# A change to a kernel

A Trainium2 kernel in raw Bass. Each change is traced through the code before it is run; then its result is given, and at the end why.

## The inputs

The reference program's inputs, by name, type and shape:

~~~text
x: float32 [3125, 256]
src: int32 [100000]
dst: int32 [100000]
edge_attr_32: float32 [100000, 32]
edge_type_3: int32 [100000]
L0_gnn_W_layer: float32 [256, 256]
L0_gnn_b_layer: float32 [256]
L0_gnn_w_a1: float32 [1, 256]
L0_gnn_b_a1: float32 [1]
L0_gnn_w_a2: float32 [1, 256]
L0_gnn_b_a2: float32 [1]
L0_ffn_attention_mask: float32 [8, 1, 1, 256]
L0_ffn_wr: float32 [256, 1]
L0_ffn_br: float32 [1]
L0_ffn_w1: float32 [256, 1024]
L0_ffn_b1: float32 [1024]
L0_ffn_w2: float32 [1024, 256]
L0_ffn_b2: float32 [256]
L1_gnn_weights: float32 [3, 3, 256, 256]
L1_gnn_roots: float32 [3, 256, 256]
L1_gnn_biases: float32 [3, 256]
L1_gnn_edge_w: float32 [32, 256]
L1_gnn_edge_b: float32 [256]
L1_ffn_Wr: float32 [256, 8]
L1_ffn_br: float32 [8]
L1_ffn_W1: float32 [8, 256, 512]
L1_ffn_b1: float32 [8, 512]
L1_ffn_W2: float32 [8, 512, 256]
L1_ffn_b2: float32 [8, 256]
L1_ffn_gamma: float32 [256]
L1_ffn_beta: float32 [256]
~~~

## The kernel

This version passes the check below. Parts that the changes do not touch are left out, as marked.

~~~python
import math
from contextlib import ExitStack
import concourse.bass as bass
from concourse import mybir
FP32 = mybir.dt.float32
BF16 = mybir.dt.bfloat16
FP16 = mybir.dt.float16
INT32 = mybir.dt.int32
ALU = mybir.AluOpType
ACT = mybir.ActivationFunctionType
X_AXIS = mybir.AxisListType.X
ds = bass.ds
P = 128
N = 3125
D = 256
NT = -(-N // P)
NP_ = NT * P
LAST = N - (NT - 1) * P
E = 100000
EP, EC = 125, 800
# ... lines 21 to 33 left out
XG = 4
# ... lines 35 to 41 left out
W_SRC, W_SEG = 32, 33
RW = 34
# ... lines 44 to 46 left out
def build(nc, t, out):
    ctx = ExitStack()
    with ctx:
# ... lines 50 to 52 left out
        def S(name):
            if name not in sems:
                sems[name] = ctx.enter_context(nc.semaphore(name))
            return sems[name]
# ... lines 57 to 62 left out
        def landed_before(l, h):
            return (64 * turns_G(h) if h < 5 else 0) + l * 64 * ((TB // 4 - h + XG - 1) // XG)
# ... lines 65 to 76 left out
            def did(self, ins):
                ins.then_inc(S(self.name), 1)
                self.n += 1
# ... lines 80 to 97 left out
        sort_mem = sb("sort_mem", [P, 7 * EC])
        keyA, keyB = (sort_mem[:EP, k * EC // 2:(k + 1) * EC // 2].bitcast(BF16) for k in range(2))
        dstm, segp = (sort_mem[:EP, (1 + k) * EC:(2 + k) * EC] for k in range(2))
        itemB = sort_mem[:EP, 3 * EC:5 * EC].rearrange("p (c e) -> p c e", c=2)
        tileA = sort_mem[:EP, 5 * EC:6 * EC]
        addrB = sort_mem[:, 6 * EC:7 * EC].bitcast(INT32)
        winpA, winpB = sb("winpA", [1, TA // 4], INT32), sb("winpB", [1, TB // 4], INT32)
# ... lines 105 to 120 left out
        raw = [acc_mem[:EP, k * EC:(k + 1) * EC].bitcast(INT32) for k in range(5)]
# ... lines 122 to 135 left out
        fill = acc_mem[:, o:o + 8 * RW]; o += 8 * RW
# ... lines 137 to 143 left out
        sent_at = acc_mem[:EP, o:o + SENT].bitcast(INT32); o += SENT
# ... lines 145 to 150 left out
        erec_mem = xnt_mem[:EP, o:o + 40 * RW]; o += 40 * RW
# ... lines 152 to 155 left out
        slot_i, row_i = (xnt_mem[:EP, o + k * 20:o + (k + 1) * 20].bitcast(INT32) for k in range(2)); o += 40
# ... lines 157 to 174 left out
        gidx = z(3136, 20, INT32).rearrange("p (h k) -> p h k", h=5)
# ... lines 176 to 186 left out
        stB = sort_mem[:, 0:80 * RW].rearrange("p (u c w) -> p u c w", u=4, c=20)
        stB_i = sort_mem[:, 80 * RW:80 * RW + 80].bitcast(INT32).rearrange("p (u c) -> p u c", u=4)
        assert 80 * RW + 80 <= 6 * EC
# ... lines 190 to 196 left out
        w_row = acc_mem[:, 0:NP_]
        o = NP_
# ... lines 199 to 201 left out
        seen = acc_mem[:, o:o + NP_ // 2].bitcast(BF16); o += NP_ // 2
        ycol = acc_mem[:, o:o + 2 * D].rearrange("p (h d) -> p h d", h=2); o += 2 * D
        assert o <= acc_end
        xt = xt_mem[:, 0:2 * NP_].rearrange("p (k n) -> p k n", k=2)
# ... lines 206 to 214 left out
        rec_mem = [x_mem[:, 16 * D + k * 4 * RW:16 * D + (k + 1) * 4 * RW] for k in range(TURN)]
        rec, reci = ([(m_ if dt == FP32 else m_.bitcast(dt)).rearrange("p (k w) -> p k w", k=4) for m_ in rec_mem]
                     for dt in (FP32, INT32))
# ... lines 218 to 227 left out
        winB = sort_mem[0:1, 16 * D:16 * D + TB].bitcast(INT32)
        winB4 = winB.rearrange("p (a b) -> p a b", b=4)
        xg = [m_[:, k * 4 * D:(k + 1) * 4 * D].rearrange("p (k d) -> p k d", k=4)
              for m_ in (sort_mem,) for k in range(XG)]
        ew = [x_mem[:, k * 4 * D:(k + 1) * 4 * D].rearrange("p (k d) -> p k d", k=4) for k in range(EW)]
        turned = sort_mem[:, 0:8 * D].rearrange("p (h n) -> p h n", h=2)
        flat = sort_mem[:, 8 * D:16 * D].rearrange("p (h m d) -> p h m d", h=2, m=4)
# ... lines 235 to 238 left out
        recB_d = dram("recB_d", [P * TB, RW])
        recA_d = dram("recA_d", [P * TA, 2])
        edge_d = dram("edge_d", [EP, EC * RW])
        h_d = dram("h_d", [NP_, HC])
        pay_d = dram("pay_d", [P, TA * HC])
        x_d = dram("x_d", [NP_, D])
        ew_d = dram("ew_d", [P, TB * D])
        x2_d = dram("x2_d", [NP_, D])
        tok_d = dram("tok_d", [1, NP_])
# ... lines 248 to 259 left out
        def _(sp):
# ... lines 261 to 278 left out
            for q in range(0, TB // 8, 27):
                n = min(27, TB // 8 - q)
                sp.dma_start(rows8[:, q:q + n, :], fill.rearrange("p (a c) -> p a c", a=1).broadcast_to([P, n, 8 * RW]))\
# ... lines 282 to 299 left out
            def stage_edges(n):
                for u in range(4):
# ... lines 302 to 305 left out
                    sp.dma_start(stB[:EP, u, :, :].rearrange("p c w -> p (c w)"),
                                 edge_d[:, ds(i * 20 * RW, 20 * RW)]).then_inc(S(f"fed{4 + u}"), 16)
# ... lines 308 to 324 left out
            for l in range(LAYERS):
# ... lines 326 to 332 left out
                if l == 0:
                    sp.wait_ge(S("edge_w_ready"), 1)
                    sp.wait_ge(S("x2_moved"), 16)
                def feed(Q):
                    h = Q % TURN
                    if Q >= TURN:
                        if l == 0:
                            sp.wait_ge(S("attr_packed"), Q - TURN + 1)
                        x_ = (Q - TURN) % XG
                        sp.wait_ge(S(f"landed{x_}"), landed_before(l, x_) + (Q - TURN) // XG * 64 + 64)
                        sp.wait_ge(S("seg_ready"), l * QB + Q - TURN + 1)
                    sp.dma_start(rec[h].rearrange("p k w -> p (k w)"),
                                 recs[:, Q * 4 * RW:(Q + 1) * 4 * RW]).then_inc(S(f"fed{h}"), 16)
                def store_ew(Q):
                    sp.wait_ge(S("ew_copied"), 2 * Q + 2)
                    sp.dma_start(ew_d[:, Q * 4 * D:(Q + 1) * 4 * D], ew[Q % EW].rearrange("p k d -> p (k d)"))\
                        .then_inc(S(f"ew_moved{Q % EW}"), 16)
                def load_ew(Q):
                    if Q < EW:
                        sp.wait_ge(S(f"ew_moved{Q}"), kept_before(l, Q))
                    sp.wait_ge(S("multiplied"), l * 2 * QB + max(0, 2 * Q - 2 * EW + 2))
                    sp.dma_start(ew[Q % EW].rearrange("p k d -> p (k d)"), ew_d[:, Q * 4 * D:(Q + 1) * 4 * D])\
                        .then_inc(S(f"ew_moved{Q % EW}"), 16)
                lag = LAG if l == 0 else EW
                for Q in range(QB + lag):
                    if Q < QB:
                        feed(Q)
                    if Q >= lag and l == 0:
                        store_ew(Q - lag)
                    elif Q >= lag:
                        load_ew(Q - lag)
            sp.wait_ge(S("multiplied"), LAYERS * 2 * QB)
            sp.wait_ge(S("seg_ready"), LAYERS * QB)
            sp.wait_ge(S("rec_turned"), QB)
            sp.dma_start(x_sb, x2_d.rearrange("(t p) d -> p t d", p=P)).then_inc(S("x2_moved"), 16)
            sp.wait_ge(S("x3_ready"), 1)
            sp.dma_start(wr_sb, t["L1_ffn_Wr"].rearrange("(k p) e -> p k e", p=P)).then_inc(S("gate_w_loaded"), 16)
            sp.dma_start(gate[0:1, 0:8], t["L1_ffn_br"].rearrange("(a e) -> a e", a=1)).then_inc(S("gate_w_loaded"), 16)
            for k, name in ((2, "L1_ffn_gamma"), (3, "L1_ffn_beta")):
                sp.dma_start(vecs[:, k, :], t[name].rearrange("(a d) -> a d", a=1).broadcast_to([P, D]))\
                    .then_inc(S("norm_w_loaded"), 16)
            sp.wait_ge(S("chosen"), 1)
            for c in range(2):
                e = sp.value_load(gate[0:1, 62 + c:63 + c].bitcast(INT32), min_val=0, max_val=NE - 1)
                sp.dma_start(w1_sb[:, :, c * FE:(c + 1) * FE],
                             t["L1_ffn_W1"][ds(e, 1), :, :].rearrange("e (k p) f -> p (e k) f", p=P)).then_inc(S("moe_w_loaded"), 16)
                sp.dma_start(w2_sb[:, 4 * c:4 * c + 4, :],
                             t["L1_ffn_W2"][ds(e, 1), :, :].rearrange("e (j p) d -> p (e j) d", p=P)).then_inc(S("moe_w_loaded"), 16)
                sp.dma_start(b1_sb[:, 4 * c:4 * c + 4],
                             t["b1_moe"][ds(e, 1), :, :].rearrange("e p j -> p (e j)")).then_inc(S("moe_w_loaded"), 16)
                sp.dma_start(vecs[:, c, :], t["L1_ffn_b2"][ds(e, 1), :].broadcast_to([P, D])).then_inc(S("moe_w_loaded"), 16)
            for t0 in range(0, NT, 5):
                sp.wait_ge(S("out_ready"), t0 // 5 + 1)
                if t0 + 5 < NT:
                    sp.dma_start(out[t0 * P:(t0 + 5) * P, :].rearrange("(t p) d -> p t d", p=P), x_sb[:, t0:t0 + 5, :])\
                        .then_inc(S("out_stored"), 16)
            sp.dma_start(out[(NT - 5) * P:(NT - 1) * P, :].rearrange("(t p) d -> p t d", p=P), x_sb[:, NT - 5:NT - 1, :])\
                .then_inc(S("out_stored"), 16)
            sp.dma_start(out[(NT - 1) * P:N, :], x_sb[0:LAST, NT - 1, :]).then_inc(S("out_stored"), 16)
            sp.wait_ge(S("out_stored"), 96)
            sp.wait_ge(S("x_loaded"), 32)
            sp.wait_ge(S("layer_w_loaded"), 16 * 13)
        @block.gpsimd
        def _(pool):
            g = nc.gpsimd
            g.memset(x_sb[:, NT - 1, :], 0.0).then_inc(S("x_zeroed"), 1)
            g.memset(fill, 0.0).then_inc(S("p_const"), 1)
            g.iota(iota, pattern=[[1, P]], base=0, channel_multiplier=0,
                   allow_small_or_imprecise_dtypes=True).then_inc(S("p_const"), 1)
            g.iota(iota_b, pattern=[[1, P]], base=0, channel_multiplier=0,
                   allow_small_or_imprecise_dtypes=True).then_inc(S("p_const"), 1)
            g.iota(iota_col, pattern=[[1, 1]], base=0, channel_multiplier=1,
                   allow_small_or_imprecise_dtypes=True).then_inc(S("p_const"), 1)
            g.iota(iotaT, pattern=[[1, TB]], base=0, channel_multiplier=0,
                   allow_small_or_imprecise_dtypes=True).then_inc(S("p_const"), 1)
            g.memset(ones, 1.0).then_inc(S("p_const"), 1)
            g.memset(ones_b, 1.0).then_inc(S("p_const"), 1)
            g.memset(zeros, 0.0).then_inc(S("p_const"), 1)
            g.memset(pick, 0.0).then_inc(S("p_const"), 1)
            g.memset(tri_b, 1.0).then_inc(S("p_const"), 1)
# ... lines 413 to 419 stand in the diff
            for c in range(SENT):
                u = c // 20 % 4
                if c >= 80 and c % 20 == 0:
                    pool.wait_ge(S(f"edges_put{u}"), c // 80 * 320)
                pool.indirect_dma_start(
                    out=recA_d, out_offset=bass.IndirectOffsetOnAxis(ap=sent_at[:, c:c + 1], axis=0),
                    in_=sent[:, c, :], in_offset=None).then_inc(S(f"edges_put{u}"), 16)
            def gather_h(i, quads=10):
                for j in range(quads):
                    h, turn, Q = j % 5, 2 * i + j // 5, 10 * i + j
                    if due(turn * 16):
                        pool.wait_ge(S(f"kept{h}"), turn * 16)
                    if due(Q - 4):
                        pool.wait_ge(S("a2_kept"), Q - 4)
                    pool.wait_ge(S("gidx_staged"), Q + 1)
                    pool.sem_inc(S("passed_pool"), 1)
                    for k in range(4):
                        pool.indirect_dma_start(
                            out=pay[:, h, k, :], out_offset=None, in_=h_d,
                            in_offset=bass.IndirectOffsetOnAxis(ap=gidx[:, h, k:k + 1], axis=0))\
                            .then_inc(S(f"landed{h}"), 16)
            pool.wait_ge(S("h_stored"), 16)
            looped(pool, TA // 40, gather_h)
            gather_h(TA // 40, TA // 4 % 10)
            def scatter_edges(n):
                for u in range(4):
                    pool.wait_ge(S(f"fed{4 + u}"), n * 32 + 32)
                    pool.sem_inc(S("passed_pool"), 1)
                    for k in range(20):
                        pool.indirect_dma_start(
                            out=recB_d, out_offset=bass.IndirectOffsetOnAxis(ap=stB_i[:EP, u, k:k + 1], axis=0),
                            in_=stB[:EP, u, k, :], in_offset=None).then_inc(S(f"edges_put{u}"), 16)
            looped(pool, BODIES // 4, scatter_edges)
            for l in range(LAYERS):
                if l == 0:
                    pool.wait_ge(S("x2_ready"), 1)
                    for u in range(4):
                        pool.wait_ge(S(f"edges_put{u}"), BODIES // 4 * 320 + SENT * 4)
                    g.memset(acc_mem, 0.0).then_inc(S("acc_zeroed"), 1)
                if l:
                    pool.wait_ge(S("flat_ready"), (l - 1) * NT + NT)
                    g.memset(acc_mem[:, 0:38 * AC], 0.0).then_inc(S("acc_zeroed"), 1)
                pool.wait_ge(S("state_stored"), l * 80 + 80)
                pool.wait_ge(S("x2_moved"), 16)
                def gather_x(i, quads=TURN):
                    for h in range(quads):
                        Q = TURN * i + h
                        pool.wait_ge(S(f"fed{h}"), fed_before(l, h) + i * 16 + 16)
                        if due(2 * Q - 2 * XG + 2):
                            pool.wait_ge(S("multiplied"), l * 2 * QB + 2 * Q - 2 * XG + 2)
                        pool.sem_inc(S("passed_pool"), 1)
# ... lines 471 to 477 stand in the diff
        @block.scalar
        def _(act):
            a = nc.scalar
            attr = t["edge_attr_32"].rearrange("(p e) f -> p (e f)", e=EC)
            def sqrt_of_var(n):
                if due(n):
                    act.wait_ge(S("var_ready"), n)
                a.activation(sd, sd, ACT.Sqrt).then_inc(S("std_ready"), 1)
            def load_attr(i, h):
                if due(i - 1):
                    act.wait_ge(S("attr_hi"), 3 * i - 3)
                    if not isinstance(i, int):
                        act.sem_inc(S("passed"), 1)
                act.dma_start(attr_in[:, h, :, :].rearrange("p c f -> p (c f)"),
                              attr[:, ds(i * 640, 640)]).then_inc(S(f"attr_loaded{h}"), 16)
            def store_base(s):
                nb = s["nb"]
                act.wait_ge(S("base_ready"), s["n"] + 1)
                for k in range(3):
                    act.dma_start(s["base_d"][k, :].rearrange("(k j b) -> j k b", j=100, b=nb),
                                  base_p[k][:100, :8 * nb].rearrange("j (k b) -> j k b", b=nb)).then_inc(S("base_stored"), 16)
                act.wait_ge(S("base_stored"), s["n"] * 48 + 48)
            def load_rows(i, h):
                if due(4 * i + 2 * h - 2):
                    act.wait_ge(S("ranked"), GROUPS_A + 4 * i + 2 * h - 2)
                rows = baseB_d[:, ds((2 * i + h) * 10 * BKT_B, 10 * BKT_B)].rearrange("s (k c) -> s k c", k=2)
                act.dma_start(kringL[EP:, 2 * h:2 * h + 2, :5 * BKT_B], rows).then_inc(S(f"row{h}"), 16)
            def make_records(i, h, n):
                act.wait_ge(S(f"attr_loaded{h}"), n * 16 + 16)
                if due(n):
                    act.wait_ge(S(f"edges_stored{h}"), n * 16)
                a.activation(erec[:, h, :, 0:F_ATTR], attr_in[:, h, :, :], ACT.Copy).then_inc(S("attr_hi"), 1)
                a.activation(erec[:, h, :, W_SRC].bitcast(INT32), itemB[:, 0, ds(i * 20, 20)].bitcast(INT32), ACT.Copy)\
                    .then_inc(S("attr_hi"), 1)
                a.activation(erec[:, h, :, W_SEG], itemB[:, 1, ds(i * 20, 20)], ACT.Copy).then_inc(S("attr_hi"), 1)
            def store_edges(i, h):
                act.wait_ge(S("attr_hi"), 3 * i + 3)
                if not isinstance(i, int):
                    act.sem_inc(S("passed"), 1)
                act.dma_start(edge_d[:, ds(i * 20 * RW, 20 * RW)],
                              erec[:, h, :, :].rearrange("p c w -> p (c w)")).then_inc(S(f"edges_stored{h}"), 16)
            act.wait_ge(S("p_const"), 12)
            store_base(SORT_B)
            store_base(SORT_A)
            act.dma_start(held[EP:, :], baseA_d).then_inc(S("held_rows"), 16)
            sqrt_of_var(1)
            def put_values(Q, h):
                act.wait_ge(S("lo_ready"), Q + 1)
                if due(4 * Q - 4):
                    act.wait_ge(S("column_put"), 4 * Q - 4)
                for k in range(4):
                    c = ds(4 * Q + k + SENT, 1)
                    a.activation(lput[:, h, k, 0, :], lone[:, h, k, :], ACT.Copy, scale=dstm[:, c]).then_inc(S("values_put"), 1)
                    a.activation(lput[:, h, k, 1, :], lone[:, h, k, :], ACT.Copy, scale=segp[:, c]).then_inc(S("values_put"), 1)
            def put_pair(i):
                for h in range(2):
                    put_values(2 * i + h, h)
            looped(act, PUT // 8, put_pair)
            def stage_quad(Q, h, turn):
                if due(Q - 4):
                    act.wait_ge(S("v_ready"), Q - 4)
                if due(turn * 64):
                    act.wait_ge(S(f"landed{h}"), turn * 64)
                act.sem_inc(S("passed"), 1)
                a.activation(gidx[:, h, :], recA[:, ds(Q * 4, 4), 0], ACT.Copy).then_inc(S("act_stepG"), 1)
                a.activation(gseg[:, h, :], recA[:, ds(Q * 4, 4), 1], ACT.Copy).then_inc(S("act_stepG"), 1)
                act.wait_ge(S("act_stepG"), Q * 2 + 2)
                act.sem_inc(S("passed"), 1)
                act.sem_inc(S("gidx_staged"), 1)
            def gather_side(n):
                for u in range(2):
                    i = 2 * n + u
                    first, last = isinstance(i, int) and i == 0, isinstance(i, int) and i == BODIES - 1
                    stage_quad(5 * i, 0, i)
                    if not first and not last:
                        load_attr(i + 1, 1 - u)
                    stage_quad(5 * i + 1, 1, i)
                    stage_quad(5 * i + 2, 2, i)
                    if not first:
                        for h in range(2):
# ... lines 558 to 616 left out
            def hidden(n, func):
# ... lines 618 to 629 left out
                chunk(6, 0, NP_ - 6 * 512)
# ... lines 631 to 647 left out
            act.dma_start(w_row, tok_d.broadcast_to([P, NP_])).then_inc(S("router_row"), 16)
# ... lines 649 to 730 left out
        def _(pe):
# ... lines 732 to 902 left out
            def two_products(n):
# ... lines 904 to 929 left out
                up(6, NP_ - 6 * 512)
                down(5, 1, 512)
                down(6, 0, NP_ - 6 * 512)
# ... lines 933 to 1027 left out
        def _(dve):
            v = nc.vector
            st = Steps(dve, "dve_step")
            dve.wait_ge(S("p_const"), 12)
# ... lines 1032 to 1039 left out
            st.did(v.tensor_copy(itemB[:, 0, :].bitcast(INT32), src_i))
# ... lines 1041 to 1051 left out
            def count(s):
# ... lines 1053 to 1078 left out
                ti = small[:nb, 2:3].bitcast(INT32)
                st.run(v.tensor_scalar(ti, cum[:nb, EC - 1:EC], 127.0, None, ALU.add))
                st.run(v.tensor_single_scalar(small[:nb, 3:4].bitcast(INT32), ti, 7, ALU.logical_shift_right))
                v.tensor_copy(small[:nb, 1:2], small[:nb, 3:4].bitcast(INT32)).then_inc(S("tiles_ready"), 1)
# ... lines 1083 to 1112 left out
                upper = winge[0:1, :T // 4].bitcast(INT32)
# ... lines 1114 to 1371 left out
                        flush_A(Q - 1, 1, wins)
                    if more:
                        logit_leak(Q + 1, (h + 1) % 2)
                    if more:
                        logit_less(Q + 1, (h + 1) % 2)
                    if not first:
                        flush_A(Q - 1, 2, wins)
                        flush_A(Q - 1, 3, wins)
            for q in range(3):
                onehot(q, q)
            logit(0, 0)
            looped(dve, TA // 16, attend)
            attend(TA // 16, TA // 4 % 4)
            wins = windows(TA // 4 - 1, winpA, BKT_A + 1)
            for k in range(4):
                flush_A(TA // 4 - 1, k, wins)
            dve.wait_ge(S("flushed"), TA)
            st.run(v.tensor_scalar(rs, acc[:, 0:NT, D], 0.0, None, ALU.is_equal))
            st.run(v.tensor_tensor(rs, rs, acc[:, 0:NT, D], ALU.add))
            st.run(v.reciprocal(rs, rs))
            for tt in range(NT):
                st.did(v.scalar_tensor_tensor(x_sb[:, tt, :], acc[:, tt, :D], rs[:, tt:tt + 1], x_sb[:, tt, :],
                                              ALU.mult, ALU.add))
            st.settle()
            dve.sem_inc(S("x1_ready"), 1)
            def token_tile(n, tt):
                dve.wait_ge(S("tok_done"), n * NT + tt + 1)
                y = ycol[:, tt % 2, :]
                v.tensor_tensor(y, bank[4 + tt % 4][:, :D], vecs[:, 1, :], ALU.add).then_inc(S("tok_added"), 1)
                dve.wait_ge(S("tok_added"), n * NT + tt + 1)
                return y
            layer_norm(2, xn, "xn2_ready", group=5)
            dve.wait_ge(S("mod_v_loaded"), 48)
            for t0 in range(0, NT, 5):
                st.run(v.tensor_tensor(dots, xn[:, t0:t0 + 5, :], vecs[:, 0:1, :].broadcast_to([P, 5, D]), ALU.mult))
                st.run(v.tensor_reduce(tok_w[:, t0:t0 + 5], dots, X_AXIS, ALU.add))
            st.did(v.tensor_scalar(real, iota_col, float(LAST), None, ALU.is_lt))
            st.did(v.tensor_scalar(low, iota, iota_col, None, ALU.is_lt))
            st.run(v.tensor_scalar(tok_w, tok_w, br_sb, None, ALU.add))
            st.run(v.tensor_scalar(tok_w[:, NT - 1:], tok_w[:, NT - 1:], real, None, ALU.mult))
            st.run(v.tensor_scalar(coef[:, 0:1], real, -1.0, 3.0e38, ALU.add, ALU.mult))
            st.run(v.tensor_tensor(tok_w[:, NT - 1:], tok_w[:, NT - 1:], coef[:, 0:1], ALU.add))
            dve.sem_inc(S("router_ready"), 1)
            dve.wait_ge(S("router_pe"), 1)
            st.run(v.tensor_copy(w_turn[:NT, :], bank[7][:NT, :P]))
            dve.sem_inc(S("router_turned"), 1)
            dve.wait_ge(S("router_row"), 16)
            st.run(v.memset(n_gt, 0.0))
            for tt in range(NT):
                w_ = tok_w[:, tt:tt + 1]
                for c, (lo_, n_, op) in enumerate(((0, tt * P, ALU.is_ge), (tt * P, NP_ - tt * P, ALU.is_gt))):
                    if n_:
                        st.run(v.scalar_tensor_tensor(seen[:, :n_], w_row[:, lo_:lo_ + n_], w_, ones[:, 0:1].broadcast_to([P, n_]),
                                                      op, ALU.mult, accum_out=n_gt[:, c, tt:tt + 1]))
                st.run(v.scalar_tensor_tensor(seen[:, :P], w_row[:, tt * P:(tt + 1) * P], w_, low, ALU.is_equal, ALU.mult,
                                              accum_out=n_gt[:, 2, tt:tt + 1]))
                cf = coef[:, tt:tt + 1]
                st.run(v.tensor_tensor(cf, n_gt[:, 0, tt:tt + 1], n_gt[:, 1, tt:tt + 1], ALU.add))
                st.run(v.tensor_tensor(cf, cf, n_gt[:, 2, tt:tt + 1], ALU.add))
                st.run(v.scalar_tensor_tensor(cf, cf, float(TOPK), w_, ALU.is_lt, ALU.mult))
                y = token_tile(0, tt)
                st.run(v.scalar_tensor_tensor(y, y, cf, xn[:, tt, :], ALU.mult, ALU.add))
                st.run(v.tensor_tensor(x_sb[:, tt, :], x_sb[:, tt, :], y, ALU.add))
                norm_stats(x_sb, tt)
            st.settle()
            dve.sem_inc(S("x2_ready"), 1)
            dve.wait_ge(S("edge_w_loaded"), 80)
            st.did(v.memset(one16, 1.0))
            st.run(v.tensor_copy(wb, be_f))
            st.run(v.tensor_tensor(be_r, be_f, wb, ALU.subtract))
            st.run(v.tensor_copy(be_p[0], be_r))
            st.run(v.tensor_tensor(be_p[1], be_r, be_p[0], ALU.subtract))
            row = small[:, 0:1].bitcast(INT32)
            st.run(v.tensor_copy(row, iota_col))
            st.run(v.tensor_single_scalar(row, row, 31, ALU.bitwise_and))
            st.run(v.tensor_copy(small[:, 1:2], row))
            for c in range(3):
                st.run(v.tensor_scalar(small[:, 2 + c:3 + c], small[:, 1:2], float(c), None, ALU.is_equal))
            st.run(v.tensor_scalar(wb, wb, small[:, 2:3], None, ALU.mult))
            for c in range(2):
# ... lines 1452 to 1457 stand in the diff
            st.settle()
            dve.sem_inc(S("edge_w_ready"), 1)
            layer_norm(3, xn, "state_ready", stats_made=True, group=5)
            for l in range(LAYERS):
                if l:
                    dve.wait_ge(S("flat_ready"), (l - 1) * NT + NT)
                    st.did(v.memset(acc_mem[:, 38 * AC:], 0.0))
                    dve.wait_ge(S("acc_zeroed"), l + 1)
                    st.settle()
                def flush_B(Q, k, wins):
                    flush(Q, k, wins, bank[5 + (4 * Q + k) % 3], S("summed"), S("flushed_b"), l * TB)
                def compare(Q):
                    h = Q % TURN
                    dve.wait_ge(S(f"fed{h}"), fed_before(l, h) + Q // TURN * 16 + 16)
                    v.tensor_tensor(oneh[:, Q % 2, :, :], iota.rearrange("p (a s) -> p a s", a=1).broadcast_to([P, 4, P]),
                                    rec[h][:, :, W_SEG:W_SEG + 1].broadcast_to([P, 4, P]), ALU.is_equal)\
                        .then_inc(S("seg_ready"), 1)
                def multiply(Q, j):
                    h = Q % XG
                    if j == 0:
                        dve.wait_ge(S(f"landed{h}"), landed_before(l, h) + Q // XG * 64 + 64)
                        if Q > 1:
                            dve.wait_ge(S("summed"), l * TB + 4 * Q - 4)
                        if l == 0:
                            dve.wait_ge(S("ew_copied"), 2 * Q + 2)
                        else:
                            dve.wait_ge(S(f"ew_moved{h}"), kept_before(l, h) + Q // EW * 16 + 16)
                    v.tensor_tensor(msg[:, Q % 2, 2 * j:2 * j + 2, :D], ew[h][:, 2 * j:2 * j + 2, :],
                                    xg[h][:, 2 * j:2 * j + 2, :], ALU.mult).then_inc(S("multiplied"), 1)
                for Q in range(QB):
                    multiply(Q, 0)
                    multiply(Q, 1)
                    if Q:
                        wins = offsets(Q - 1)
                        flush_B(Q - 1, 0, wins)
                        flush_B(Q - 1, 1, wins)
                    compare(Q)
                    if Q:
                        flush_B(Q - 1, 2, wins)
                        flush_B(Q - 1, 3, wins)
                wins = offsets(QB - 1)
                for k in range(4):
                    flush_B(QB - 1, k, wins)
                dve.wait_ge(S("flushed_b"), l * TB + TB)
                if l == 0:
                    st.run(v.tensor_scalar(inv, acc[:, 0:BKT_B, D], 1.0, None, ALU.max))
                    st.run(v.reciprocal(inv, inv))
                dve.sem_inc(S("inv_ready"), 1)
                def copy_turned(tt, h):
                    if due(tt - 1):
                        dve.wait_ge(S("applied"), l * NT + tt - 1)
                    for b in range(2):
                        dve.wait_ge(S("flat_turned"), l * 2 * NT + 2 * tt + b + 1)
                        v.tensor_copy(turned[:, h, b * 512:(b + 1) * 512], bank[2 * h + b]).then_inc(S("turn_copied"), 1)
                def update(tt, h):
                    dve.wait_ge(S("applied"), l * NT + tt + 1)
                    xx = xn_mem[:, ds(tt * D, D)]
                    if due(tt):
                        dve.wait_ge(S("updated"), l * NT + tt)
                    v.tensor_tensor(biased, bank[4 + h][:, :D], vecs[:, l, :], ALU.add).then_inc(S("biased"), 1)
                    dve.wait_ge(S("biased"), l * NT + tt + 1)
                    v.scalar_tensor_tensor(xx, biased, 0.0, xx, ALU.max, ALU.add).then_inc(S("updated"), 1)
                def finish(tt):
                    if tt == 0:
                        dve.wait_ge(S("x2_moved"), 32)
                    dve.wait_ge(S("updated"), l * NT + tt + 1)
                    if tt == NT - 1:
                        st.run(v.tensor_scalar(xn[:, tt, :], xn[:, tt, :], real, None, ALU.mult))
                    st.run(v.tensor_tensor(x_sb[:, tt, :], x_sb[:, tt, :], xn[:, tt, :], ALU.add))
                    norm_stats(x_sb, tt)
                if l == LAYERS - 1:
                    copy_turned(0, 0)
                    for tt in range(NT):
                        if tt + 1 < NT:
                            copy_turned(tt + 1, (tt + 1) % 2)
                        update(tt, tt % 2)
                        if tt >= 6:
                            for done in range(min(tt, 2 * (tt - 6)), min(tt + 1, 2 * (tt - 5))):
                                finish(done)
                    continue
# ... lines 1538 to 1586 left out
            st.run(v.tensor_copy(G(62, 64).bitcast(INT32), G(50, 52)))
# ... lines 1588 to 1640 left out
~~~

## The check

Each version is built for the chip and then run in the instruction-level simulator with its race detector on. The run must end, and the outputs must be finite and agree with the reference within bounds. A version can fail by a data race, a semaphore race, a deadlock, NaN or inf, wrong values, a read of memory that it has not written, or a refusal by the build. The simulator fills memory that was never written with NaN and refuses most reads of bytes that still belong to an earlier tile. The race detector takes semaphore waits and drains, with what follows from them, as order. Queue order serves between TensorE's matmuls and transposes, except in the row-tile case below; on another engine it does not order a compute instruction's write after an earlier compute instruction's read, whatever the distance. It also counts as data races, when nothing orders them, two engines on one PSUM bank and 32-partition quadrant, reads included; two matmuls from different row tiles of one tiling mode into one bank and quadrant; and two Pool instructions in which different Q7 cores both read or both write the same 16 partitions, the cores being counted from each operand's start partition. A wait on an engine's compute instruction covers its earlier compute instructions. Most reads of SBUF or PSUM bytes last written under another tensor's name are refused, padding included.

## Change 1, to the kernel above

~~~diff
--- before.py
+++ after.py
@@ -413,7 +413,8 @@
             pool.wait_ge(S("p_const"), 10)
             g.memset(pick[:, 79:80], 1.0).then_inc(S("p_const"), 1)
             g.memset(fill.rearrange("p (t c) -> p t c", c=RW)[:, :, W_SEG:W_SEG + 1], -1.0).then_inc(S("p_const"), 1)
-            pool.wait_ge(S("p_const"), 12)
+            g.memset(fill.bitcast(INT32).rearrange("p (t c) -> p t c", c=RW)[:, :, W_SRC:W_SRC + 1], 2 * NP_).then_inc(S("p_const"), 1)
+            pool.wait_ge(S("p_const"), 13)
             pool.sem_inc(S("fill_ready"), 1)
             pool.wait_ge(S("sent_ready"), 1)
             pool.wait_ge(S("filled"), 16 * (1 + -(-(TB // 8) // 27)))
@@ -471,7 +472,8 @@
                         for k in range(4):
                             pool.indirect_dma_start(
                                 out=xg[h % XG][:, k, :], out_offset=None, in_=x_d,
-                                in_offset=bass.IndirectOffsetOnAxis(ap=reci[h][:, k, W_SRC:W_SRC + 1], axis=0))\
+                                in_offset=bass.IndirectOffsetOnAxis(ap=reci[h][:, k, W_SRC:W_SRC + 1], axis=0),
+                                bounds_check=NP_ - 1, oob_is_err=False)\
                                 .then_inc(S(f"landed{h % XG}"), 16)
                 looped(pool, TB // 4 // TURN, gather_x)
                 gather_x(TB // 4 // TURN, TB // 4 % TURN)
@@ -1452,6 +1454,7 @@
                 st.run(v.scalar_tensor_tensor(wb, be_p[c], small[:, 3 + c:4 + c], wb, ALU.mult, ALU.add))
             st.did(v.memset(msg[:, :, :, D:AC], 1.0))
             dve.wait_ge(S("acc_zeroed"), 1)
+            st.did(v.memset(sort_mem[:, 0:XG * 4 * D], 0.0))
             for k in range(4):
                 st.run(v.tensor_scalar(winB4[:, :, k], winpB, 7 * k, 127, ALU.logical_shift_right, ALU.bitwise_and))
             st.did(v.tensor_scalar(winB, winB, float(AC), None, ALU.mult))
~~~

### Trace

1. Hunks, in order.
 - Pool setup: a third late memset writes 2*NP_ = 6400 as INT32 into column W_SRC = 32 of each of the 8 records in `fill` (acc_mem), raising p_const to 13. The pool wait becomes 13.
 - gather_x: each gather into xg (sort_mem) gains `bounds_check=NP_ - 1` = 3199 and `oob_is_err=False`.
 - DVE: after `acc_zeroed` >= 1, a memset of sort_mem[:, 0:4096] to 0.0 through `st.did`.

2. p_const count. The increments are fill, iota, iota_b, iota_col, iotaT, ones, ones_b, zeros, pick, tri_b = 10, matching `wait_ge(..., 10)`. Then come pick column 11, W_SEG 12 and W_SRC 13. Act and DVE still wait for 12. Could a different increment meet that wait? All increments come from one engine's stream, so the twelfth is always the W_SEG memset, and 13 only raises the value further. Neither waiter needs column 32.

3. Does the new memset collide inside fill? Column 33 gets -1.0 and column 32 gets 6400, which are disjoint bytes. Both instructions start at the same partition, so core k handles the same 16 partitions in each. The first `memset(fill, 0.0)` lies behind the wait for 10. `fill_ready` is incremented only after p_const >= 13. The 4-byte INT32 write to SBUF is ordinary, and the bitcast keeps shape [P, 272].

4. Who consumes fill? The printed SP line copies it into rows8, 27 groups at a time. The expected count is `16 * (1 + ...)`, so one more fill DMA exists in left-out lines. It may initialise recA_d from columns 32:34, the only (index, -1) pair among the pool constants. Would padded A records then carry 6400 into gather_h, which passes no `bounds_check`? stage_quad reads `recA[:, ds(Q * 4, 4), 0]` and `..., 1` from the same view, and only the output `gidx` is INT32. The matching -1.0 segment is a float pattern, so that view appears to be FP32. Integer bits 6400 read as fp32 are a subnormal near 9e-42, and the copy to INT32 gives 0, the former index. The declaration of recA is left out, so this is the weakest point. On the printed reading it stays in bounds.

5. B records. Real edges overwrite their slots through scatter_edges, with W_SRC copied INT32 to INT32. Padding keeps src 6400 and seg -1. In gather_x `reci` is the int32 view, so 6400 > 3199 and the row is skipped. Real sources are below 3125 and pass. Seen as fp32 in `rec`, 6400 is finite, as are the integer bits of real sources.

6. What lies in xg where rows are skipped? xg[k] covers k*1024 to (k+1)*1024, together 0:4096, exactly the memset. For Q = 0..3 skipped rows read 0.0. At Q = 4 they hold the previous turn's gather or zero, both finite. In layer 1 the area holds layer 0's `turned` (0:2048) and `flat` (2048:4096), or earlier gathered rows, also finite. `msg` is finite, and compare() matches iota 0..127 against seg -1, so the one-hot is all zeros and 0 times finite adds 0. The ones column D is masked alike, so the degree counts stay unchanged.

7. Memset against earlier users. stB occupies 0:2720 and is read by scatter DMAs. The pool waits `edges_put{u}` at BODIES // 4 * 320 + SENT * 4 for each u before acc_zeroed, and DVE waits acc_zeroed >= 1. itemB 2400:4000 is read by act in make_records; attr_hi precedes each edge store, whose data stage_edges loads and whose rows are scattered before acc_zeroed. SP's waits there are left out, yet reading edge_d needs them. tileA begins at 4000; its visible declaration shows no late reader, and on partition 0 winB already overwrote it from 4096.

8. Memset against later users. winB starts at 16 * D = 4096, where the memset ends, so there is no overlap with the following `st.run`. `st.settle()` follows before edge_w_ready. The first gather needs `state_stored` >= 80, which follows layer_norm(3) on DVE, after that settle. A gather therefore cannot land under the memset.

9. Semaphores of skipped rows. multiply waits landed counts of 64 per quad. The gather still issues as one DMA, and the Trainium skill's DMA page has the 16 increments count engine completions, not rows. The skill does not say how an out-of-bounds row is treated; the flag requests no error. Counts, with four gathers per quad, are unchanged.

10. Weighing. No printed line yields a race, a lost count or an unwritten read. The riskiest new access is multiply reading skipped xg rows, closed by `memset(sort_mem[:, 0:XG * 4 * D], 0.0)` and its settle. The remaining doubt is recA's hidden fill and view. The forecast is a pass.

Verdict before the run: it passes the check (chance of passing: 80 in 100).

### Result

The version passed the check. It also gave the right result on a Trainium2 chip.

## Why change 1 passed

A near version produced NaN or inf:

~~~text
NonfiniteError: sort_mem has 768 nan elements, 1.171875%
~~~

From that version to this one:

~~~diff
--- before.py
+++ after.py
@@ -1455,4 +1455,5 @@
             st.did(v.memset(msg[:, :, :, D:AC], 1.0))
             dve.wait_ge(S("acc_zeroed"), 1)
+            st.did(v.memset(sort_mem[:, 0:XG * 4 * D], 0.0))
             for k in range(4):
                 st.run(v.tensor_scalar(winB4[:, :, k], winpB, 7 * k, 127, ALU.logical_shift_right, ALU.bitwise_and))
~~~

The weak point is what `xg` holds where a gather row is skipped. Padding records now carry `2 * NP_` = 6400 in `W_SRC`, above `NP_ - 1` = 3199, so with `oob_is_err=False` their rows are not written, while `multiply` reads all of `xg[h][:, 2 * j:2 * j + 2, :]`. The one-hot cannot mask a NaN, since 0 times NaN is NaN.

`v.memset(sort_mem[:, 0:XG * 4 * D], 0.0)` covers columns 0:4096, exactly the four `xg` slots, so a skipped row holds zero, and later an earlier row or layer 0's `turned` and `flat`. It follows `acc_zeroed`, which follows the last `edges_put` waits, and precedes `st.settle()`. `winB` starts at 4096 and is written afterwards.

The near version lacks only this line. Its message fits the read: 768 / 0.01171875 = 65536 = 128 × 2 × 256, one `multiply` operand, and 768 is three rows of 256. The message names no instruction. The source is likely sort-time leftovers or partitions 125 to 127, since `stB` is loaded only for `:EP`; no run shows which. Before the change every row was fetched, so leftovers were always overwritten. The deciding rule, a skipped row keeps its old bytes, comes from the code and the message.

The trace in hindsight. Step 6 decided it, with step 8: it matched the memset to the 0:4096 span of `xg` and followed the skipped rows through layers 0 and 1. Step 7's "winB already overwrote it from 4096" holds, on partition 0, of the code before the change, but it says nothing of the columns at stake: the memset ends at 4096, and of `tileA` it clears 4000:4096, which `winB` does not cover. Step 7 also passes over `keyA`, `keyB`, `dstm` and `segp`, which lie in columns 0:2400 under the memset. The late readers of `tileA` and `keyB` are not printed. Step 7 also leans on unseen SP waits, and step 4 guesses at the second fill DMA and at `recA`'s view. The pass settles that these do no harm in the check, not why. It also settles step 9's doubt: the `landed` counts are still met with rows skipped.

To carry over. When a gather begins to skip out-of-bounds rows, check that its whole destination holds finite data, written after the memory's former users and before the first gather, even if a zero one-hot masks those rows later.
